# A change to a kernel

A Trainium2 kernel in raw Bass. Each change is traced through the code before it is run; then its result is given, and at the end why.

## The inputs

From the reference program:

~~~python
kernel_name = 'mk_sandwich_d4_jaxref_r8_8b810b'
~~~

The reference program's inputs, by name, type and shape:

~~~text
L0_attn_x: float32 [8, 256, 128]
L0_attn_W_in: float32 [128, 416]
L0_attn_conv_k: float32 [4, 1, 160]
L0_attn_theta: float32 [1, 1, 32, 4, 8]
L0_attn_decay_slopes: float32 [28]
L0_attn_anchor_slopes: float32 [4]
L0_attn_score_scale: float32 [32]
L0_attn_W_re: float32 [4, 4]
L0_attn_W_im: float32 [4, 4]
L0_attn_norm_scale: float32 [8]
L0_attn_W_out: float32 [128, 128]
L0_ffn_w1: float32 [8, 512, 128]
L0_ffn_w2: float32 [8, 128, 256]
L0_ffn_router_w: float32 [8, 128]
L1_attn_Wqkv: float32 [384, 128]
L1_attn_bqkv: float32 [384]
L1_attn_Wout: float32 [128, 128]
L1_attn_bout: float32 [128]
L1_ffn_Wr: float32 [8, 128]
L1_ffn_W1: float32 [8, 128, 512]
L1_ffn_b1: float32 [8, 512]
L1_ffn_W2: float32 [8, 512, 128]
L1_ffn_b2: float32 [8, 128]
L2_attn_W_attn: float32 [128, 384]
L2_attn_W_proj: float32 [128, 128]
L2_ffn_ln1_weight: float32 [128]
L2_ffn_ln1_bias: float32 [128]
L2_ffn_ln2_weight: float32 [128]
L2_ffn_ln2_bias: float32 [128]
L2_ffn_qkv_weight: float32 [192, 128]
L2_ffn_proj_weight: float32 [128, 128]
L2_ffn_router_weight: float32 [128, 8]
L2_ffn_moe_w1: float32 [8, 128, 256]
L2_ffn_moe_w2: float32 [8, 256, 128]
L3_attn_Wc_down: float32 [128, 64]
L3_attn_Wq_up: float32 [64, 128]
L3_attn_Wkv_up: float32 [64, 16]
L3_attn_Wc_proj: float32 [128, 128]
L3_ffn_w_gate: float32 [16, 128]
L3_ffn_w1_e: float32 [16, 64, 128]
L3_ffn_w3_e: float32 [16, 64, 128]
L3_ffn_w2_e: float32 [16, 128, 64]
L3_ffn_w1_s: float32 [128, 128]
L3_ffn_w3_s: float32 [128, 128]
L3_ffn_w2_s: float32 [128, 128]
~~~

## The kernel

This version passes the check below. Parts that the changes do not touch are left out, as marked.

~~~python
from contextlib import ExitStack
import numpy as np
import concourse.bass as bass
from concourse import mybir
ALU = mybir.AluOpType
ACT = mybir.ActivationFunctionType
AX = mybir.AxisListType
F32 = mybir.dt.float32
BF16 = mybir.dt.bfloat16
POOL_GROUPS = 3
P = 128
NB, L = 8, 256
# ... lines 13 to 15 left out
(L0_ATTN, L0_FFN, L1_ATTN, L1_FFN, L2_ATTN, L2_FFN, L3_ATTN, L3_FFN) = range(8)
# ... lines 17 to 21 left out
QH = KQ * HC
CHUNKS = 4
HALF_M = NM // 2
# ... lines 25 to 27 left out
NH, HD = 16, 8
SM_SCALE = 1.0 / float(np.sqrt(np.float32(HD)))
PARTS = 7 * HD
AUG = 3
# ... lines 32 to 36 left out
E8, F8 = 8, 256
# ... lines 38 to 41 left out
NG = 4
# ... lines 43 to 65 left out
def block_program(nc, x, packs, packs_bf, out):
    ctx = ExitStack()
    with ctx:
# ... lines 69 to 77 left out
        X = sb("X", [P, NB * T, D])
# ... lines 79 to 104 left out
        QS, KS = sb("QS", [P, T * NH, SLOT], BF16), sb("KS", [P, T * NH, SLOT], BF16)
        QT, KT = sb("QT", [P, NH // 2, L], BF16), sb("KT", [P, NH // 2, L], BF16)
# ... lines 107 to 131 left out
        def there(u):
            return 0 <= u < NB
# ... lines 134 to 143 left out
        lg, ex = sb("lg", [P, T, E16]), sb("ex", [P, T, E16])
        gmx, gsm = sb("gmx", [P, T]), sb("gsm", [P, T])
# ... lines 146 to 164 left out
        PSB = PS[:].bitcast(BF16)
# ... lines 166 to 170 left out
        GATES = {l: PS[:, b, o:o + T * E16].rearrange("p (t e) -> p t e", t=T)
# ... lines 172 to 180 left out
        a_w, a_soft, a_z, a_q, a_lg, a_p, a_red, a_trig, a_pp, a_cum, a_pr, a_sum, a_arg, a_sil, a_ty, a_yT = (
            sem("a_" + n) for n in "w soft z q lg p red trig pp cum pr sum arg sil ty yT".split())
        AT = {l: {n: sem(f"t{l}_{n}") for n in (own + " qkv tr m st pt pv ot otr o oT oTs").split()}
              for l, own in ((L1_ATTN, "ld ks qs kq va s mx mtr mev"), (L2_ATTN, "ld ks qs kq va pn"),
                             (L3_ATTN, "ld ks qs kq va s mx mtr mev lat lats"))}
        FF = {l: {n: sem(f"f{l}_{n}") for n in ("gate ge gx g y o oc " + own).split()}
              for l, own in ((L0_FFN, "hn sg"), (L1_FFN, ""), (L2_FFN, "c rk"), (L3_FFN, "hn sg cn c cT"))}
        m_ld, m_kp, m_vp = sem("m_ld"), sem("m_kp"), sem("m_vp")
        m_xst, m_xrs, m_st, m_rs, m_n1, m_tr, m_n1T, m_qkv, m_sc, m_ex, m_ao, m_aT, m_aTs, m_y = (
            sem("m_" + n) for n in "xst xrs st rs n1 tr n1T qkv sc ex ao aT aTs y".split())
        run = RUN
        order = {l: n for n, l in enumerate(run)}
# ... lines 193 to 198 left out
        tail0, k = {}, 0
# ... lines 200 to 206 left out
        COPIES = {L1_ATTN: 4, L2_ATTN: 4, L3_ATTN: 3}
        LOADS = {L1_ATTN: 2, L2_ATTN: 2, L3_ATTN: 1}
        KEY_HEADS = {L1_ATTN: NH, L2_ATTN: NH, L3_ATTN: 1}
# ... lines 210 to 222 left out
        def split_keys(engine, l):
            nk = KEY_HEADS[l]
            kn = slice(0, T * NH, NH) if nk == 1 else slice(0, T * NH)
            cur, dst = kf[:, 0:T * nk], KS[:].rearrange("p n (s d) -> p n s d", d=HD)[:, kn]
# ... lines 227 to 238 left out
            engine.sem_inc(AT[l]["ks"], 1)
        def split_queries(engine, l, par):
            dst = QSs[par].rearrange("p n (s d) -> p n s d", d=HD)
# ... lines 242 to 248 left out
            engine.tensor_tensor(dst[:, :, 2:6:3, :], spread(qf[:], 2), spread(dst[:, :, 1, :], 2), ALU.subtract)
            engine.drain()
            engine.sem_inc(AT[l]["qs"], 1)
        def own_head(l):
            n = order[l]
            return n == 0 or run[n - 1] == L2_FFN
        hTs = (hT, hN[:])
        shares_of = (cw, cwn)
        LAST_CHUNKS = 5
        last_hTs = (hT, hN[:], oT[:])
        ones_state = last_hTs
        hidden_of = lambda u, c: cb[:, 2 * (u % 2) + c]
        Y1 = [PS[:, 5 + n, 0:L].rearrange("p (t d) -> p t d", t=T) for n in range(2)]
        def short(room, u):
            return room[:].rearrange("p a b -> p (a b)")[:, 0:T * NH * (u + 1)].rearrange("p (h s) -> p h s", s=u + 1)
        def key_products(engine, u, n):
            t, g, ns = n // NG, n % NG, u + 1
# ... lines 266 to 268 left out
        def value_products(engine, u, n):
            t, g, ns = n // NG, n % NG, u + 1
            return engine.tensor_tensor(prod[:, n, 0:4 * HD * ns].rearrange("p (q d s) -> p q d s", q=4, s=ns),
                                        short(ex2, u)[:, 4 * n:4 * n + 4, :].unsqueeze(2).to_broadcast([P, 4, HD, ns]),
                                        VC[:, t, g, :, 0:ns].unsqueeze(1).to_broadcast([P, 4, HD, ns]), ALU.mult)
# ... lines 274 to 296 left out
        def _(pool):
# ... lines 298 to 304 left out
            def tail_rstd(count):
                rstd(tl_stat, tl_rstd, count, tmv, tve, trs)
# ... lines 307 to 314 left out
            for l in run:
# ... lines 316 to 326 left out
                if l in (L1_ATTN, L3_ATTN):
# ... lines 328 to 335 left out
                    def one(i, par):
                        if within(i, 1):
                            values_for(i + 1, 1 - par)
                        if within(i, 2):
                            head_rstd(i + (head0[l] + 4))
                            pool.wait_ge(a["ld"], (i + 3) * LOADS[l])
                            pool.wait_ge(a["tr"], (i + 2) * COPIES[l])
# ... lines 343 to 353 left out
                if l == L2_ATTN:
# ... lines 355 to 362 left out
                    def one(i, par):
                        if within(i, 1):
                            pool.wait_ge(a["ld"], (i + 2) * LOADS[l])
                            pool.wait_ge(a["tr"], (i + 1) * COPIES[l])
# ... lines 367 to 372 left out
                        if within(i, -1):
                            tail_rstd(i + tail0[l])
# ... lines 375 to 379 left out
                if l == L1_FFN:
                    behind = AT[L2_ATTN]
# ... lines 382 to 391 stand in the diff
                            split_keys(pool, L2_ATTN)
                        if i == NB - 1:
                            split_queries(pool, L2_ATTN, 0)
                    continue
                if l == L2_FFN:
                    def inner_rstd(u):
                        rstd(m_st, m_rs, u + 1, nmv, nve, nrs)
                    mine = range(T * NG - POOL_GROUPS, T * NG)
# ... lines 400 to 445 left out
                if l in FF:
                    head_rstd(head0[l] + 2)
                    if l == L0_FFN:
                        pool.wait_ge(x_done, 1 + tail0[l])
# ... lines 450 to 483 left out
        def _(act):
# ... lines 485 to 492 left out
            for l in run:
# ... lines 494 to 544 left out
                elif l in (L1_ATTN, L3_ATTN):
                    a = AT[l]
                    width, ntr, half = (2 * L if l == L1_ATTN else 384), COPIES[l], NH // 4
# ... lines 548 to 550 left out
                    def parts_copy(u, n, dst, bank=7):
                        act.wait_ge(a["tr"], u * ntr + (n + 1))
                        act.activation(dst, PSB[:, bank, 0:dst.shape[1] * L].rearrange("p (a b) -> p a b", b=L),
                                       ACT.Copy).then_inc(a["kq"], 1)
# ... lines 555 to 570 left out
                    def one(i, par):
                        A, M, B, D = within(i, 0), within(i, 1), within(i, 2), within(i, -1)
                        lo, hi = slice(0, half), slice(half, 2 * half)
# ... lines 574 to 606 left out
                elif l == L2_ATTN:
                    a, half = AT[l], NH // 4
                    lo, hi = slice(0, half), slice(half, 2 * half)
                    def parts_copy(u, n, dst, bank=7):
                        act.wait_ge(a["tr"], u * 4 + (n + 1))
                        act.activation(dst, PSB[:, bank, :].rearrange("p (a b) -> p a b", b=L),
                                       ACT.Copy).then_inc(a["kq"], 1)
# ... lines 614 to 629 left out
                    def one(i, par):
                        A, B, D = within(i, 0), within(i, 1), within(i, -1)
                        for p in range(NH // 2):
# ... lines 633 to 638 left out
                            if p == 3 and B:
                                parts_copy(i + 1, 0, KTs[1 - par][:, lo])
                            if p == 4 and D:
                                outputs_copy(i - 1)
                            if p == 4 and B:
                                parts_copy(i + 1, 1, KTs[1 - par][:, hi])
                            if p == 5 and B:
                                parts_copy(i + 1, 2, QTs[1 - par][:, lo])
# ... lines 647 to 653 stand in the diff
                    act.wait_ge(w_in["l2f"], 16)
                    def inner_copy(u):
# ... lines 656 to 658 left out
                    def short_exp(u):
                        act.wait_ge(m_sc, u + 1)
                        act.activation(short(ex2, u), short(sc2, u), ACT.Exp).then_inc(m_ex, 1)
# ... lines 662 to 664 left out
                    def gate_exp(u):
                        act.wait_ge(f["ge"], u + 1)
                        act.activation(ex[:, :, 0:E8], lg[:, :, 0:E8], ACT.Exp).then_inc(f["gx"], 1)
# ... lines 668 to 694 left out
                    gate_exp(0)
                    short_copy(1)
                    warm(ACT.Gelu_apprx_tanh)
# ... lines 698 to 712 stand in the diff
                elif l == L3_FFN:
                    f = FF[l]
                    def gate_exp(u):
                        act.wait_ge(f["ge"], u + 1)
                        act.activation(ex[:], lg[:], ACT.Exp, scale=-1.0).then_inc(f["gx"], 1)
# ... lines 718 to 732 left out
                    def result_copy(u):
                        act.wait_ge(f["o"], u * LAST_CHUNKS + (LAST_CHUNKS + 2))
                        if u:
                            act.wait_ge(x_done, u + (tail0[l] + 1))
                        act.activation(acc[:], Y, ACT.Copy).then_inc(f["oc"], 1)
# ... lines 738 to 740 left out
                    for i in range(NB):
                        for c in range(LAST_CHUNKS):
# ... lines 743 to 749 left out
                            if c == 4 and there(i + 2):
                                gate_exp(i + 2)
                    result_copy(NB - 1)
                elif l == L1_FFN:
                    f = FF[l]
                    act.wait_ge(w_in["l1f"], 16)
                    def gate_exp(u):
                        act.wait_ge(f["ge"], u + 1)
                        act.activation(ex[:, :, 0:E8], lg[:, :, 0:E8], ACT.Exp).then_inc(f["gx"], 1)
                    def state_copy(u):
                        act.wait_ge(hd_tr, u + (head0[l] + 1))
                        act.activation(ones_state[u % 3], TR, ACT.Copy).then_inc(hd_hT, 1)
                    def hidden(u):
                        act.wait_ge(f["g"], u + 1)
# ... lines 764 to 767 left out
                                                 PS[:, 2 * (u % 2) + j // 2, (j % 2) * L:(j % 2 + 1) * L], ACT.Gelu,
                                                 bias=w("l1f", "b1")[:, j:j + 1])
# ... lines 770 to 781 stand in the diff
                        act.wait_ge(f["ge"], u + 1)
                        act.activation(ex[:, :, 0:E8], lg[:, :, 0:E8], ACT.Exp).then_inc(f["gx"], 1)
                    gate_exp(0)
# ... lines 785 to 796 left out
        def _(pe):
            ident = w("const", "ident")
            identb = w("cbf", "ident")
            def head_transpose(l, i):
                pe.wait_ge(hd_h, i + (head0[l] + 2))
                for t in range(T):
                    ins = pe.transpose(TR[:, t * P:(t + 1) * P], h[:, t, :], ident)
                ins.then_inc(hd_tr, 1)
            pe.wait_ge(w_in["const"], 16)
            pe.sem_inc(x_done, 1)
            for l in run:
                if own_head(l):
# ... lines 809 to 812 left out
                        ins = pe.transpose(TR[:, t * P:(t + 1) * P], h[:, t, :], ident)
# ... lines 814 to 822 stand in the diff
                def y_free(i):
                    pe.wait_ge(x_done, i + (tail0[l] + 1))
                if l == L0_ATTN:
# ... lines 826 to 845 left out
                    def cumulate(u, c):
# ... lines 847 to 850 left out
                        for g in range(2):
                            dst = PS[:, 2 + 2 * (c % 2) + g, :]
# ... lines 853 to 908 left out
                elif l in (L1_ATTN, L3_ATTN):
# ... lines 910 to 912 left out
                    ntr, half, rows = COPIES[l], NH // 4, PARTS + AUG
# ... lines 914 to 1228 left out
                elif l == L2_FFN:
                    f, GATE = FF[l], GATES[l]
# ... lines 1231 to 1233 left out
                    pe.sem_inc(f["oc"], 2)
# ... lines 1235 to 1260 left out
                    def router(u):
                        pe.wait_ge(hd_hT, u + (head0[l] + 2))
                        if u == 1:
                            pe.wait_ge(f["oc"], 3)
                        for t in range(T):
                            ins = pe.matmul(GATE[:, t, 0:E8], hTs[u % 2][:, t * P:(t + 1) * P], w("l2f", "router"),
                                            start=True, stop=True)
                        ins.then_inc(f["gate"], 1)
# ... lines 1269 to 1275 left out
                    def up(u, c):
                        pe.wait_ge(f["y"], u * E8 + (c + 1))
                        for b in range(2):
                            ins = pe.matmul(PS[:, 2 * (c % 2), b * L:(b + 1) * L],
                                            w("l2f", "w1")[:, (2 * c + b) * P:(2 * c + b + 1) * P], hTs[u % 2],
                                            start=True, stop=True)
                        ins.then_inc(f["g"], 1)
                    def down(u, c):
                        pe.wait_ge(f["y"], u * E8 + (c + 3))
                        pe.wait_ge(f["oc"], u * E8 + (c + 1))
                        for t in range(T):
                            for b in range(2):
                                ins = pe.matmul(PS[:, 4 + c % 2, t * P:(t + 1) * P],
                                                y[:, c % 2, b * L + t * P:b * L + (t + 1) * P],
                                                w("l2f", "w2")[:, (2 * c + b) * D:(2 * c + b + 1) * D],
                                                start=b == 0, stop=b == 1)
                        ins.then_inc(f["o"], 1)
# ... lines 1293 to 1298 left out
                    head_transpose(l, 0)
                    inner_transpose(2)
                    short_qkv(2)
                    router(0)
                    up(0, 0)
                    short_transpose(1)
                    short_project(1)
                    earlier(0)
# ... lines 1307 to 1331 stand in the diff
                        if there(i + 2):
                            short_transpose(i + 2)
                        if there(i + 1):
                            up(i + 1, 0)
                        down(i, 7)
                        if there(i + 2):
                            short_project(i + 2)
                elif l == L3_FFN:
                    f, GATE, name = FF[l], GATES[l], "l3f"
# ... lines 1341 to 1343 left out
                    pe.sem_inc(f["oc"], 2)
# ... lines 1345 to 1349 left out
                    def router(u):
                        unit_ready(u)
                        if u == 1:
                            pe.wait_ge(f["ge"], 1)
                        for t in range(T):
                            ins = pe.matmul(GATE[:, t, 0:E16], last_hTs[u % 3][:, t * P:(t + 1) * P], w(name, "router"),
                                            start=True, stop=True)
                        ins.then_inc(f["gate"], 1)
                    def up(u, c):
# ... lines 1359 to 1378 left out
                    def down(u, c):
                        n = u * LAST_CHUNKS + c
                        pe.wait_ge(f["y"], n + 3)
                        if c == 0:
                            pe.wait_ge(f["oc"], u + 2)
# ... lines 1384 to 1411 left out
                elif l == L1_FFN:
                    f, GATE, name = FF[l], GATES[l], "l1f"
# ... lines 1414 to 1420 left out
                    def router(u):
                        unit_ready(u)
                        if u:
                            pe.wait_ge(f["ge"], u)
                        for t in range(T):
                            ins = pe.matmul(GATE[:, t, 0:E8], ones_state[u % 3][:, t * P:(t + 1) * P], w(name, "router"),
                                            start=True, stop=True)
                        ins.then_inc(f["gate"], 1)
                    def up(u):
                        unit_ready(u)
                        if u >= 2:
                            pe.wait_ge(f["y"], u - 1)
                        for j in range(4):
                            ins = pe.matmul(PS[:, 2 * (u % 2) + j // 2, (j % 2) * L:(j % 2 + 1) * L],
                                            w(name, "w1")[:, j * P:(j + 1) * P], ones_state[u % 3], start=True, stop=True)
                        ins.then_inc(f["g"], 1)
                    def down(u):
                        pe.wait_ge(f["y"], u + 1)
                        if u >= 2:
                            pe.wait_ge(f["oc"], u - 1)
# ... lines 1441 to 1447 left out
                    def project_behind():
                        pe.wait_ge(w_in["l2a"], 16)
                        unit_ready(NB)
                        pe.wait_ge(f["ge"], NB)
                        for t, bank in ((0, 4), (1, 7)):
                            pe.matmul(PS[:, bank, 0:3 * D], ones_state[NB % 3][:, t * P:(t + 1) * P], w("l2a", "wqkv"),
                                      start=True, stop=True).then_inc(behind["qkv"], 1)
                    unit_ready(0)
                    router(0)
                    state_transpose(1)
# ... lines 1458 to 1467 stand in the diff
                            project_behind()
                        else:
                            pe.wait_ge(behind["ld"], LOADS[L2_ATTN])
                            state_transpose(NB + 1)
                    down(NB - 1)
                else:
                    f, GATE = FF[l], GATES[l]
# ... lines 1475 to 1477 left out
                    pe.sem_inc(f["oc"], 2)
                    def router(src):
                        for t in range(T):
                            ins = pe.matmul(GATE[:, t, 0:E8], src[:, t * P:(t + 1) * P], w("l0f", "router"),
                                            start=True, stop=True)
                        ins.then_inc(f["gate"], 1)
                    unit_ready(0)
                    router(hT)
                    with pe.Fori(0, NB) as i:
                        unit_ready(i)
                        def up(c):
                            pe.wait_ge(f["y"], i * E8 + (c + 1))
                            for g in range(2):
                                for b in range(2):
                                    at = ((c * 2 + g) * 2 + b) * P
                                    ins = pe.matmul(PS[:, 2 * (c % 2) + g, b * L:(b + 1) * L],
                                                    w("l0f", "w1")[:, at:at + P], hT[:], start=True, stop=True)
                            ins.then_inc(f["g"], 1)
                        def down(c):
                            pe.wait_ge(f["y"], i * E8 + (c + 3))
                            pe.wait_ge(f["oc"], i * E8 + (c + 1))
# ... lines 1499 to 1516 left out
        def _(dve):
# ... lines 1518 to 1538 left out
            def tail_add(l, i, src):
                dve.wait_ge(tl_rstd, i + (tail0[l] + 1))
# ... lines 1541 to 1550 left out
            def gate_less_max(f, GATE, u):
                dve.wait_ge(f["gate"], u + 1)
                g8 = GATE[:, :, 0:E8]
# ... lines 1554 to 1557 left out
            def gate_share(f, u, cw):
                e8 = ex[:, :, 0:E8]
# ... lines 1560 to 1588 left out
            for l in run:
# ... lines 1590 to 1698 left out
                elif l in (L1_ATTN, L3_ATTN):
                    a = AT[l]
                    name = {L1_ATTN: "l1a", L3_ATTN: "l3a"}[l]
                    ntr, nk, half = COPIES[l], KEY_HEADS[l], NH // 4
# ... lines 1703 to 1724 left out
                    def parts_copy(n, dst, bank):
                        dve.wait_ge(a["tr"], n + 1)
                        dve.tensor_copy(dst, PSB[:, bank, 0:dst.shape[1] * L].rearrange("p (a b) -> p a b", b=L))\
                           .then_inc(a["kq"], 1)
                    def maximum(u, hh):
                        dve.wait_ge(a["s"], u * NH + (hh + 1))
                        keys = L if l == L1_ATTN else P
                        dve.tensor_reduce(mx[:, hh, 0:nm],
                                          PS[:, 2 + hh % 2, 0:nm * keys].rearrange("p (t k) -> p t k", t=nm),
                                          AX.X, ALU.max).then_inc(a["mx"], 1)
# ... lines 1735 to 1763 left out
                    def result_stats(u):
                        dve.wait_ge(y_ready, u + (res0[l] + 1))
                        if l == L1_ATTN:
                            dve.tensor_tensor(acc[:], Y, w(name, "bout").unsqueeze(1).to_broadcast([P, T, D]), ALU.add)
                            dve.drain()
                        tail_stats(result)
                    def one(i, par):
                        M, B, D_ = within(i, 1), within(i, 2), within(i, -1)
# ... lines 1772 to 1803 left out
                    parts_copy(ntr - 2, KT[:, 0:1] if l == L3_ATTN else KT[:, half:], 3)
# ... lines 1805 to 1811 stand in the diff
                        if t == 0 and (not isinstance(u, int) or u > 1):
# ... lines 1813 to 1815 left out
                        dve.tensor_copy(qf[:, at], PS[:, bank, 0:D].rearrange("p (a d) -> p a d", d=HD))
# ... lines 1817 to 1825 stand in the diff
                        ov = osb[:].rearrange("p t (g j d) -> p t g j d", g=NH // HG, j=HG)
# ... lines 1827 to 1829 left out
                    def weights(u, p):
# ... lines 1831 to 1833 left out
                        dve.scalar_tensor_tensor(PG[p], PG[p], 0.01, PG[p], ALU.add, ALU.mult).then_inc(a["m"], 1)
                    def one(i, par):
                        A, B, C, D_ = within(i, 0), within(i, 1), within(i, 2), within(i, -1)
                        for p in range(NH // 2):
# ... lines 1838 to 1849 left out
                            if p == 6 and D_:
# ... lines 1851 to 1858 stand in the diff
                elif l == L2_FFN:
                    f, GATE = FF[l], GATES[l]
# ... lines 1861 to 1868 left out
                    def hidden_state(u):
                        dve.wait_ge(m_xrs, u)
                        for t in range(T):
                            dve.tensor_scalar(H1[:, u * T + t, :], X[:, u * T + t, :],
                                              xmv[:, t, 0:1], xrs[:, t:t + 1], ALU.subtract, ALU.mult)
                    def inner_stats(u):
                        for t in range(T):
                            dve.bn_stats(nst[:, t, :], H1[:, u * T + t, :])
# ... lines 1877 to 1880 left out
                    def inner_norm(u):
                        dve.wait_ge(m_rs, u + 1)
                        for t in range(T):
                            ins = dve.tensor_scalar(n1[:, t, :], H1[:, u * T + t, :], nmv[:, t, 0:1],
                                                    nrs[:, t:t + 1], ALU.subtract, ALU.mult)
                        ins.then_inc(m_n1, 1)
                    mine = range(T * NG - POOL_GROUPS)
# ... lines 1888 to 1898 left out
                    def short_less_max(u):
                        sc = short(sc2, u)
                        dve.tensor_tensor(sc, sc, mx2[:].unsqueeze(2).to_broadcast([P, T * NH, u + 1]),
                                          ALU.subtract).then_inc(m_sc, 1)
# ... lines 1903 to 1924 left out
                    def result_stats():
                        for t in range(T):
                            dve.bn_stats(tst[:, t, :], acc[:, t, :])
                    def result_moments():
                        for t in range(T):
                            ins = dve.bn_aggr(tmv[:, t, :], tst[:, t, :])
                        ins.then_inc(tl_stat, 1)
                    def result_norm(u):
                        dve.wait_ge(tl_rstd, u + (tail0[l] + 1))
# ... lines 1934 to 1939 left out
                    g8, e8, r8 = GATE[:, :, 0:E8], ex[:, :, 0:E8], rank[:, :, 0:E8]
                    own8 = lambda u: shares_of[u % 2][:, :, 0:E8]
                    over8 = lambda b: b[:].unsqueeze(2).to_broadcast([P, T, E8])
                    square = lambda b: b[:, :, 0:E8 * E8].rearrange("p t (j i) -> p t j i", i=E8)
                    lower8 = w("const", "rank8").rearrange("p (a j i) -> p a j i", a=1, i=E8).to_broadcast([P, T, E8, E8])
                    def gate_max(u):
                        dve.wait_ge(f["gate"], u + 1)
                        dve.tensor_reduce(gmx[:], g8, AX.X, ALU.max)
                    def gate_less(u):
                        dve.tensor_tensor(lg[:, :, 0:E8], g8, over8(gmx), ALU.subtract).then_inc(f["ge"], 1)
                    def gate_sum(u):
                        dve.wait_ge(f["gx"], u + 1)
                        dve.tensor_reduce(gsm[:], e8, AX.X, ALU.add)
                    def gate_inverse():
                        return dve.reciprocal(gsm[:], gsm[:])
                    def gate_parts(u):
                        dve.tensor_tensor(own8(u), e8, over8(gsm), ALU.mult)
# ... lines 1957 to 1979 left out
                    def combine(u, c):
                        dve.wait_ge(f["o"], u * E8 + (c + 3))
                        for t in range(T):
                            ins = dve.scalar_tensor_tensor(acc[:, t, :], PS[:, 4 + c % 2, t * P:(t + 1) * P],
                                                           shares_of[u % 2][:, t, c:c + 1],
                                                           H1[:, u * T + t, :] if c == 0 else acc[:, t, :],
                                                           ALU.mult, ALU.add)
                        ins.then_inc(f["oc"], 1)
# ... lines 1988 to 2069 left out
                    gate_inverse().then_inc(f["rk"], 1)
# ... lines 2071 to 2076 left out
                    for i in range(NB):
                        g, s, n = i + 1, i + 2, i + 3
                        G, S, N = there(g), there(s), there(n)
                        if S:
                            some_key_products(s, mine)
                        if N:
                            outer_stats(n)
                        dve.drain()
                        if N:
                            outer_moments()
                        combine(i, 0)
                        if S:
                            short_scores(s)
                        dve.drain()
# ... lines 2091 to 2149 stand in the diff
                            dve.drain()
                            counted(g)
                        combine(i, 5)
                        dve.drain()
                        if G:
                            gate_inverse().then_inc(f["rk"], 1)
                        if S:
# ... lines 2157 to 2184 left out
                elif l == L3_FFN:
                    f, GATE = FF[l], GATES[l]
# ... lines 2187 to 2189 left out
                    def logits(u):
                        dve.wait_ge(f["gate"], u + 1)
                        dve.tensor_scalar(lg[:], GATE, -80.0, None, ALU.max).then_inc(f["ge"], 1)
                    def plus_one(u):
                        dve.wait_ge(f["gx"], u + 1)
# ... lines 2195 to 2262 left out
                    def result_stats(u):
                        dve.wait_ge(f["oc"], u + 3)
                        for t in range(T):
                            dve.bn_stats(tst[:, t, :], acc[:, t, :])
                    def result_moments():
                        for t in range(T):
                            ins = dve.bn_aggr(tmv[:, t, :], tst[:, t, :])
                        ins.then_inc(tl_stat, 1)
# ... lines 2271 to 2330 left out
                    for i in range(NB):
                        g, s = i + 1, i + 2
                        G, S, D_ = there(g), there(s), there(i - 1)
# ... lines 2334 to 2416 left out
                    result_stats(NB - 1)
                    dve.drain()
                    result_moments()
                    dve.drain()
                    result_norm(NB - 1)
                    dve.drain()
                    result_add(NB - 1)
                elif l == L1_FFN:
                    f, GATE = FF[l], GATES[l]
                    behind = AT[L2_ATTN]
                    g8, e8 = GATE[:, :, 0:E8], ex[:, :, 0:E8]
                    over8 = lambda b: b[:].unsqueeze(2).to_broadcast([P, T, E8])
                    shares1 = (cw, cwn)
                    def state_stats(u):
                        for t in range(T):
                            dve.bn_stats(hst[:, t, :], X[:, (u % NB) * T + t, :])
# ... lines 2433 to 2436 left out
                    def result(u):
                        dve.wait_ge(f["o"], u + 1)
                        dve.tensor_tensor(acc[:], Y1[u % 2], w("l1f", "b2").unsqueeze(1).to_broadcast([P, T, D]), ALU.add)\
                           .then_inc(f["oc"], 1)
# ... lines 2441 to 2443 left out
                    def result_stats():
                        for t in range(T):
                            dve.bn_stats(tst[:, t, :], acc[:, t, :])
                    def result_moments():
                        for t in range(T):
                            ins = dve.bn_aggr(tmv[:, t, :], tst[:, t, :])
                        ins.then_inc(tl_stat, 1)
                    def result_norm(u):
                        dve.wait_ge(tl_rstd, u + (tail0[l] + 1))
                        for t in range(T):
                            dve.tensor_scalar(tn[:, t, :], acc[:, t, :], tmv[:, t, 0:1], trs[:, t:t + 1],
                                              ALU.subtract, ALU.mult)
                    def result_add(u):
                        dve.tensor_tensor(X[:, u * T:(u + 1) * T, :], X[:, u * T:(u + 1) * T, :], tn[:], ALU.add)\
                           .then_inc(x_done, 1)
                    def gate_max(u):
                        dve.wait_ge(f["gate"], u + 1)
                        dve.tensor_reduce(gmx[:], g8, AX.X, ALU.max)
                    def gate_less(u):
                        dve.tensor_tensor(lg[:, :, 0:E8], g8, over8(gmx), ALU.subtract).then_inc(f["ge"], 1)
                    def gate_sum(u):
                        dve.wait_ge(f["gx"], u + 1)
                        dve.tensor_reduce(gsm[:], e8, AX.X, ALU.add)
                    def gate_inverse():
                        dve.reciprocal(gsm[:], gsm[:])
                    def gate_parts(u):
                        dve.tensor_tensor(shares1[u % 2][:, :, 0:E8], e8, over8(gsm), ALU.mult)
                    def load_behind():
                        dve.wait_ge(behind["qkv"], LOADS[L2_ATTN])
                        for t, bank in ((0, 4), (1, 7)):
                            at = slice(t * NH, (t + 1) * NH)
                            part = lambda n: PS[:, bank, n * D:(n + 1) * D].rearrange("p (a d) -> p a d", d=HD)
# ... lines 2476 to 2481 left out
                    gate_max(0)
                    dve.drain()
                    gate_less(0)
                    head_norm(X, 1, head0[l] + 2)
                    dve.drain()
# ... lines 2487 to 2539 stand in the diff
                        dve.tensor_copy(cw[:, :, 0:E8], cwn[:, :, 0:E8])
                        dve.drain()
                    def combine(u, c):
# ... lines 2543 to 2550 left out
                        ins.then_inc(f["oc"], 1)
# ... lines 2552 to 2617 left out
def kernel(**inputs):
# ... lines 2619 to 2632 left out
    arrays = {
# ... lines 2634 to 2641 left out
        "l0f": _pack(PACKS["l0f"], dict(
            router=v["L0_ffn_router_w"].T, w1=v["L0_ffn_w1"].transpose(2, 0, 1),
# ... lines 2644 to 2647 left out
        "l1f": _pack(PACKS["l1f"], dict(
            router=v["L1_ffn_Wr"].T, w1=v["L1_ffn_W1"][E8 - 1], b1=v["L1_ffn_b1"][E8 - 1].reshape(4, P).T,
# ... lines 2650 to 2656 left out
        "l3a": _pack(PACKS["l3a"], dict(
            down=v["L3_attn_Wc_down"], up=np.concatenate([v["L3_attn_Wq_up"], v["L3_attn_Wkv_up"]], axis=1),
# ... lines 2659 to 2671 left out
~~~

## The check

Each version is built for the chip and then run in the instruction-level simulator with its race detector on. The run must end, and the outputs must be finite and agree with the reference within bounds. A version can fail by a data race, a semaphore race, a deadlock, NaN or inf, wrong values, a read of memory that it has not written, or a refusal by the build. The simulator fills memory that was never written with NaN and refuses most reads of bytes that still belong to an earlier tile. The race detector takes semaphore waits and drains, with what follows from them, as order. Queue order serves between TensorE's matmuls and transposes, except in the row-tile case below; on another engine it does not order a compute instruction's write after an earlier compute instruction's read, whatever the distance. It also counts as data races, when nothing orders them, two engines on one PSUM bank and 32-partition quadrant, reads included; two matmuls from different row tiles of one tiling mode into one bank and quadrant; and two Pool instructions in which different Q7 cores both read or both write the same 16 partitions, the cores being counted from each operand's start partition. A wait on an engine's compute instruction covers its earlier compute instructions. Most reads of SBUF or PSUM bytes last written under another tensor's name are refused, padding included.

## Change 1, to the kernel above

~~~diff
--- before.py
+++ after.py
@@ -382,10 +382,10 @@
                     head_rstd(head0[l] + 2)
                     head_rstd(head0[l] + 3)
                     for i in range(NB + 1):
+                        if there(i - 1):
+                            tail_rstd(i + tail0[l])
                         if i + 3 <= NB + 1:
                             head_rstd(i + (head0[l] + 4))
-                        if there(i - 1):
-                            tail_rstd(i + tail0[l])
                         if i == NB - 2:
                             pool.wait_ge(behind["ld"], LOADS[L2_ATTN])
                             pool.sem_inc(pool_turn, 1)
@@ -647,7 +647,9 @@
                             if p == 6 and B:
                                 parts_copy(i + 1, 3, QTs[1 - par][:, hi])
                     parts_copy(0, 0, KT[:, lo], 2)
+                    parts_copy(0, 1, KT[:, hi], 3)
                     parts_copy(0, 2, QT[:, lo], 0)
+                    parts_copy(0, 3, QT[:, hi], 1)
                     iterations(act, l, one)
                 elif l == L2_FFN:
                     f = FF[l]
@@ -698,15 +700,15 @@
                     for i in range(NB):
                         for c in range(E8):
                             hidden(i, c)
-                            if c == 1 and there(i + 1):
+                            if c == 2 and there(i + 1):
                                 state_copy(i + 1)
                             if c == 3 and there(i + 2):
                                 short_exp(i + 2)
                             if c == 3 and there(i + 1):
                                 gate_exp(i + 1)
-                            if c == 5 and there(i + 3):
+                            if c == 6 and there(i + 3):
                                 inner_copy(i + 3)
-                            if c == 6 and there(i + 3):
+                            if c == 7 and there(i + 3):
                                 short_load(i + 3)
                             if c == 7 and there(i + 2):
                                 short_copy(i + 2)
@@ -770,12 +772,11 @@
                         ins.then_inc(f["y"], 1)
                     gate_exp(0)
                     state_copy(1)
-                    gate_exp(1)
                     for i in range(NB):
                         hidden(i)
+                        if there(i + 1):
+                            gate_exp(i + 1)
                         state_copy(i + 2)
-                        if there(i + 2):
-                            gate_exp(i + 2)
                 else:
                     f, GATE = FF[l], GATES[l]
                     def gate_exp(u):
@@ -814,9 +815,7 @@
                     ins.then_inc(hd_tr, 1)
                 if order[l] == 1:
                     pe.wait_ge(cbf_ready, 1)
-                if l == L2_ATTN:
-                    pe.wait_ge(FF[L1_FFN]["oc"], NB)
-                elif order[l]:
+                if order[l] and l != L2_ATTN:
                     pe.wait_ge(x_done, 1 + tail0[l])
                 def unit_ready(i):
                     pe.wait_ge(hd_hT, i + (head0[l] + 1))
@@ -1307,25 +1306,25 @@
                     for i in range(NB):
                         up(i, 1)
                         down(i, 0)
-                        if there(i + 1):
-                            head_transpose(l, i + 1)
                         up(i, 2)
                         down(i, 1)
                         if there(i + 1):
-                            router(i + 1)
+                            head_transpose(l, i + 1)
                         up(i, 3)
                         down(i, 2)
+                        if there(i + 1):
+                            router(i + 1)
                         up(i, 4)
                         down(i, 3)
                         up(i, 5)
                         down(i, 4)
+                        up(i, 6)
                         if there(i + 3):
                             inner_transpose(i + 3)
-                        up(i, 6)
                         down(i, 5)
+                        up(i, 7)
                         if there(i + 3):
                             short_qkv(i + 3)
-                        up(i, 7)
                         if there(i + 1):
                             earlier(i + 1)
                         down(i, 6)
@@ -1458,10 +1457,10 @@
                     router(1)
                     for i in range(NB):
                         up(i)
+                        if there(i - 1):
+                            down(i - 1)
                         if i < NB - 1:
                             state_transpose(i + 2)
-                        if there(i - 1):
-                            down(i - 1)
                         if there(i + 2):
                             router(i + 2)
                         elif i == NB - 2:
@@ -1805,7 +1804,7 @@
                     parts_copy(ntr - 1, QT[:, half:], 1)
                     iterations(dve, l, one)
                 elif l == L2_ATTN:
-                    a, half = AT[l], NH // 4
+                    a = AT[l]
                     def load_qkv(u, t, par, bank=7):
                         if t == 0 and (not isinstance(u, int) or u > 0):
                             dve.wait_ge(a["qs"], u)
@@ -1817,9 +1816,6 @@
                         dve.tensor_copy(kf[:, at], PS[:, bank, D:2 * D].rearrange("p (a d) -> p a d", d=HD))
                         dve.tensor_scalar(vfs[par][:, at], PS[:, bank, 2 * D:3 * D].rearrange("p (a d) -> p a d", d=HD),
                                           1e-3, None, ALU.mult).then_inc(a["ld"], 1)
-                    def parts_copy(n, dst, bank):
-                        dve.wait_ge(a["tr"], n + 1)
-                        dve.tensor_copy(dst, PSB[:, bank, :].rearrange("p (a b) -> p a b", b=L)).then_inc(a["kq"], 1)
                     def normalise(u):
                         dve.wait_ge(a["otr"], u + 1)
                         O = PS[:, 4:6, :].rearrange("p b (g t j r) -> p t (b g) j r", g=2, t=T, j=HG)
@@ -1851,8 +1847,6 @@
                                 tail_add(l, i - 1, Y)
                             if p == 7 and C:
                                 load_qkv(i + 2, 0, par)
-                    parts_copy(1, KT[:, half:], 3)
-                    parts_copy(3, QT[:, half:], 1)
                     head_stats(X, 2)
                     load_qkv(1, 0, 1)
                     iterations(dve, l, one)
@@ -2091,59 +2085,60 @@
                         combine(i, 1)
                         if S:
                             short_max(s)
+                        dve.drain()
+                        if S:
+                            short_less_max(s)
+                        if N:
+                            hidden_state(n)
+                        dve.drain()
+                        combine(i, 2)
+                        if N:
+                            inner_stats(n)
                         if G:
                             gate_max(g)
                         dve.drain()
-                        if S:
-                            short_less_max(s)
                         if G:
                             gate_less(g)
                         if N:
-                            hidden_state(n)
-                        dve.drain()
-                        combine(i, 2)
-                        if N:
-                            inner_stats(n)
-                        dve.drain()
-                        if N:
                             inner_moments()
                         combine(i, 3)
-                        if G:
-                            gate_sum(g)
                         if S:
                             short_sum(s)
                         dve.drain()
-                        if G:
-                            gate_inverse()
                         if S:
                             dve.reciprocal(sm2[:], sm2[:])
                             value_products(dve, s, 0)
                             value_products(dve, s, 1)
+                        if G:
+                            gate_sum(g)
+                        dve.drain()
+                        if G:
+                            gate_inverse()
+                        if N:
+                            inner_norm(n)
                         dve.drain()
                         if G:
                             gate_parts(g)
-                        if N:
-                            inner_norm(n)
+                        if S:
+                            value_products(dve, s, 2)
                         dve.drain()
                         if G:
                             compared(g)
-                        if S:
-                            value_products(dve, s, 2)
+                        combine(i, 4)
                         dve.drain()
                         if G:
                             ties()
-                        combine(i, 4)
+                        if S:
+                            value_products(dve, s, 3)
                         dve.drain()
                         if G:
                             beaten()
                         if S:
-                            value_products(dve, s, 3)
+                            for m in mine[4:]:
+                                value_products(dve, s, m)
                         dve.drain()
                         if G:
                             ranked()
-                        if S:
-                            for m in mine[4:]:
-                                value_products(dve, s, m)
                         dve.drain()
                         if G:
                             chosen(g)
@@ -2487,53 +2482,45 @@
                     state_stats(2)
                     dve.drain()
                     state_moments()
-                    gate_sum(0)
-                    dve.drain()
-                    gate_inverse()
-                    dve.drain()
-                    gate_parts(0)
-                    gate_max(1)
-                    dve.drain()
-                    gate_less(1)
                     for i in range(NB + 1):
                         t, g, s, n = i - 1, i + 1, i + 2, i + 3
                         if s == NB + 1:
                             load_behind()
+                        if there(g):
+                            gate_max(g)
                         if s <= NB + 1:
                             head_norm(X, s % NB, s + (head0[l] + 1))
+                        dve.drain()
+                        if there(g):
+                            gate_less(g)
                         if there(t):
                             result(t)
                         dve.drain()
                         if there(t):
                             result_share(t)
+                        dve.drain()
+                        if there(t):
+                            result_stats()
+                        if there(i):
+                            gate_sum(i)
+                        dve.drain()
+                        if there(t):
+                            result_moments()
+                        if there(i):
+                            gate_inverse()
+                        dve.drain()
+                        if there(i):
+                            gate_parts(i)
                         if n <= NB + 1:
                             state_stats(n)
                         dve.drain()
-                        if there(t):
-                            result_stats()
                         if n <= NB + 1:
                             state_moments()
-                        dve.drain()
-                        if there(t):
-                            result_moments()
-                        if there(g):
-                            gate_sum(g)
-                        dve.drain()
-                        if there(g):
-                            gate_inverse()
-                        if there(s):
-                            gate_max(s)
-                        dve.drain()
-                        if there(g):
-                            gate_parts(g)
-                        if there(s):
-                            gate_less(s)
-                        dve.drain()
                         if there(t):
                             result_norm(t)
                             dve.drain()
                             result_add(t)
-                            dve.drain()
+                        dve.drain()
                 else:
                     f, GATE = FF[l], GATES[l]
                     def take_shares():
~~~

### Trace

1. The hunks in order.
- Pool, L1_FFN: `tail_rstd(i + tail0[l])` goes ahead of `head_rstd(i + (head0[l] + 4))`; touches the statistics semaphores only.
- ACT, L2_ATTN: adds `parts_copy(0, 1, KT[:, hi], 3)` and `parts_copy(0, 3, QT[:, hi], 1)`; banks 3 and 1, KT, QT, `tr`, `kq`.
- ACT, L2_FFN: `state_copy`, `inner_copy`, `short_load` each one chunk later.
- ACT, L1_FFN: `gate_exp(1)` leaves the prologue; `gate_exp(i + 1)` now stands between `hidden(i)` and `state_copy(i + 2)`; touches `lg`, `ex`, `ge`, `gx`.
- PE, layer head: the L2_ATTN wait on `FF[L1_FFN]["oc"]` to NB goes.
- PE, L2_FFN: head transpose, router, inner transpose and `short_qkv` later.
- PE, L1_FFN: `down(i - 1)` ahead of `state_transpose(i + 2)`.
- DVE, L2_ATTN: local `half`, `parts_copy` and its two calls go.
- DVE, L2_FFN: gate and short-attention steps rearranged.
- DVE, L1_FFN: gate steps rearranged, prologue shortened; touches `lg`, `ex`, `gmx`, `gsm`, `cw`, `cwn`.

2. Pool, L1_FFN. On DVE, trip i now runs `result_moments()` for unit i-1 and then `state_moments()` for unit i+3. Pool's new order matches that. On trip NB-2 = 6, Pool does `tail_rstd` for unit 5, `head_rstd` for head0+10, then waits for `behind["ld"]` at 2. `load_behind` opens DVE trip 7, whose predecessors need only those two rstd results and earlier ones. No cycle.

3. L2_ATTN parts. `half` is 4, so `lo` is 0:4 and `hi` is 4:8, the same ranges DVE wrote. ACT waits for `tr` at 1, 2, 3, 4 in turn, then reads banks 2, 3, 0, 1. Four `kq` increments still occur, now all from ACT. PSUM is readable by ScalarE and the output is SBUF, so the operands are legal. Whether DVE still uses `half` in L2_ATTN lies partly in lines left out.

4. L2_FFN. Does a later transpose wait for something that waits for it? PE issues `up(i, 2)`, `down(i, 1)`, the head transpose, `up(i, 3)`, `down(i, 2)`, then router(i+1). ACT takes `state_copy(i + 1)` after hidden chunk 2, whose `up` is already out, and router needs only that copy. DVE's `gate_max(g)` follows combine(i, 2), served by `down(i, 2)`. `gate_exp` after hidden chunk 3 follows `up(i, 3)`. The inner transpose follows `up(i, 6)`, and ACT's `inner_copy` now follows hidden chunk 6; `short_qkv` follows `up(i, 7)` and `short_load` follows hidden chunk 7. The printed orders agree, with no cycle seen. For `ex`: gate_exp(i+1) waits for `ge` from `gate_less(i + 1)` in DVE trip i, after trip i-1's `gate_parts(i)`. That read is covered.

5. PE head of L2_ATTN. Does DVE still read Y1 banks 5 and 6 when L2_ATTN's matmuls write them? Without the `oc` wait, an order would have to come from waits in the L2_ATTN body. Those PE lines are left out, so this stays open and is not counted.

6. L1_FFN, first as a cycle question. PE: router(0), state_transpose(1), router(1) with `ge` at 1, then trip 0: up(0), state_transpose(2), router(2) with `ge` at 2. DVE: `gate_less(0)` gives `ge` 1; trip 0 has `gate_max(1)` waiting for `gate` at 2, which router(1) gives; then `gate_less(1)` gives `ge` 2. ACT: gate_exp(0), state_copy(1), hidden(0), gate_exp(1), state_copy(2). router(2) needs state_copy(2), which needs `ge` 2, already given. Middle trip 3: `result(2)` needs `o` at 3 from `down(2)`, issued after `up(3)`; that needs `y` at 3 from hidden(2). Trip 6: `project_behind()` needs state_copy(8) and `ge` at 8, from `gate_less(7)` in DVE trip 6. The printed sequence advances.

7. L1_FFN, `lg`. `gate_less(1)` now writes `lg` before `gate_sum(0)` has waited for `gx`. Is gate_exp(0)'s read of `lg` over? `gate_max(1)` waits for `gate` at 2; that is router(1), which has `unit_ready(1)`, that is, state_copy(1) on ACT. state_copy(1) follows gate_exp(0) there, and a wait on it covers the earlier instruction. In trip i the same chain runs gate_exp(i), state_copy(i+1), router(i+1), gate_max(i+1). The `lg` rewrite is ordered.

8. L1_FFN, `ex`. There is one `ex`. ACT writes it by `act.activation(ex[:, :, 0:E8], lg[:, :, 0:E8], ACT.Exp)` after `act.wait_ge(f["ge"], u + 1)`. DVE reads it in `dve.tensor_reduce(gsm[:], e8, AX.X, ALU.add)` and again in `gate_parts`. What orders gate_exp(i+1) after the reads for unit i?
Before the change, `gate_parts(0)` preceded `gate_less(1)`, and in the loop `gate_parts(g)` preceded `gate_less(s)`; the `ge` increment therefore covered the last read of `ex`.
After it, DVE trip 0 is: gate_max(1), head_norm, drain, gate_less(1) with `ge` to 2, drains, gate_sum(0) after `gx` at 1, drain, inverse, drain, gate_parts(0).
ACT after hidden(0) has gate_exp(1), whose wait is `ge` at 2. That increment precedes both reads for unit 0.

9. Other orders that might cover step 8. `hidden(0)` waits for `g` at 1, from up(0), which needs only `unit_ready(0)`. state_copy(1) needs the transpose of state 1, normalised before the DVE loop. Four lines inside `hidden` are left out; to help, they would have to wait for a DVE signal after `gate_parts(0)`, and neither `gate_parts` nor `gate_sum` increments anything. The first printed signal after it in trip 0 would come from the state moments for unit 3, which unit 0's hidden layer has no printed use for. In middle trip 3, gate_exp(4) waits for `ge` at 5 from `gate_less(4)`, while gate_sum(3) and gate_parts(3) come later in that trip. hidden(3) depends on up(3), whose `y` wait is 2, and on PE's earlier `down(1)` and router(4); router(4) waits for `ge` at 4, from DVE trip 2. None reaches DVE's later reads in trip 3. On trip 6 gate_exp(7) meets gate_sum(6) and gate_parts(6) likewise; trip 7 has no gate_exp(8).

10. Could the reads be ordered from the DVE side instead? gate_sum(0) waits for `gx` at 1, which says gate_exp(0) is done, nothing about gate_exp(1). The engines run in parallel and synchronise only through semaphores, as the Trainium skill's architecture overview states. So ACT's write of `ex` for unit i+1 and DVE's reads for unit i are unordered both ways. If ACT comes first, unit i's shares also use unit i+1's exponentials, a further consequence of the same overlap.

11. Weighing. The `ex` overlap is shown by printed waits and exists on every schedule as a missing order, first at gate_exp(1) against gate_sum(0) and gate_parts(0). The missing `oc` wait before L2_ATTN is only possible and comes later. No cycle was found. Wrong shares would be a consequence of the same overlap, so the race detector is expected to report first: a data race on SBUF `ex` between ACT and DVE in L1_FFN.

Verdict before the run: it fails with a data race (chance of passing: 5 in 100).

### Result

The version failed with a data race.

~~~text
RaceCondition: Single-core race (core 0)
WRITE(ex) without proper synchronization with prior op READ(ex) which is DVE instruction #1141, but this WRITE is only synchronized with DVE instructions through #1138.
Prior Instruction I-11768 : DVE TensorTensor out=[dt.float32@cw_set:[[32, 128], [16, 2], [1, 8]]] in=[dt.float32@ex_set:[[32, 128], [16, 2], [1, 8]], dt.float32@gsm_set:[[2, 128], [1, 2], [0, 8]]] op=AluOpType.mult 
Current Instruction I-2136 : ACT Activation wait:S[f3_ge]>=2 out=[dt.float32@ex_set:[[32, 128], [16, 2], [1, 8]]] in=[dt.float32@lg_set:[[32, 128], [16, 2], [1, 8]], 0, 1, 0] func=ActivationFunctionType.Exp  update:S[f3_gx]++1
~~~

## Trying a fix

Step 8 found it: ACT's WRITE(ex), waiting `f3_ge` >= 2, is ordered through DVE #1138, while `gate_parts(0)` reads `ex` in #1141. The repair must raise `ge` from behind that last read, so `gate_less(g)` moves behind `gate_parts(i)`; the deferred exponential on ACT stays.

~~~diff
--- before.py
+++ after.py
@@ -2492,6 +2492,4 @@
                             head_norm(X, s % NB, s + (head0[l] + 1))
                         dve.drain()
-                        if there(g):
-                            gate_less(g)
                         if there(t):
                             result(t)
@@ -2512,4 +2510,6 @@
                         if there(i):
                             gate_parts(i)
+                        if there(g):
+                            gate_less(g)
                         if n <= NB + 1:
                             state_stats(n)
~~~

The `ge` increment for unit i+1 now follows both reads of `ex` for unit i. The later signal closes no cycle: `gate_sum(i)` needs `ge` at i+1, `result(i - 1)` needs hidden(i-1), and PE's `project_behind` needs `gate_less(7)` from trip 6. `gmx` keeps its drains. The main risk is a second fault at the removed `oc` wait before L2_ATTN, whose body is left out. Chance of passing: 77 in 100.

The patched version passed the check.

The run confirms that with `gate_less(g)` behind `gate_parts(i)` the whole patched version passes; it was not run on a chip. The patch cures the fault. It gives up the early `gate_less(g)`, hence the overlap of `gate_exp(i + 1)` with the share steps of unit i; a separate signal from `gate_parts`, awaited in `gate_exp`, would keep `gate_less` early. So the try was too strict where it said that the repair "must raise `ge`" from behind the last read. No hunk of change 1 was tested alone.

## Why change 1 failed

A signal that lets another engine refill a single buffer has to follow the last read of what the buffer holds. In the passing kernel `gate_parts(0)` preceded `gate_less(1)`, and in the loop `gate_parts(g)` preceded `gate_less(s)`, so `ge` covered that read.

On a chip the engines synchronise only through semaphores, by the architecture page of the Trainium skill, so unit 0's shares may use unit 1's exponentials. Whether the accesses overlap in time was not run.

The trace in hindsight. Steps 7 and 8 hold: the rewrite of `lg` was ordered, the one of `ex` was not. Step 9 kept a reservation for four left-out lines in `hidden`; the message settles it.

Step 3 has one false phrase: `hi` and `lo` were called "the same ranges DVE wrote". DVE wrote only `KT[:, half:]` and `QT[:, half:]`, that is 4:8; ACT already wrote the `lo` parts. Step 1 is too narrow on Pool: `rstd(tl_stat, tl_rstd, count, tmv, tve, trs)` takes the statistics buffers too, not "the statistics semaphores only".

Step 4 is false where it says that the router of L2_FFN "needs only that copy": for unit 1 it also has `pe.wait_ge(f["oc"], 3)`. PE adds 2 to `oc` beforehand and `combine(0, 0)` adds the third, served by `down(0, 0)`, which PE issues earlier, so this wait closes no cycle.

Step 5, the removed `oc` wait ahead of L2_ATTN, rested on left-out lines. The patched version also lacks that wait and passes, so in the simulator it is no fault there; the chip is not run.

To carry over. When a software-pipelined loop is reordered so that the next unit's producer signal precedes the current unit's reads, check whether that signal was also the only release of a single buffer, here `ex`.
